# A change to a kernel

A Trainium2 kernel in raw Bass for eight cores. Each change is traced through the code before it is run; then its result is given, and at the end why.

## The inputs

The reference program's inputs, by name, type and shape, before any split over the cores:

~~~text
L0_attn_x: float32 [4, 2048, 2048]
L0_attn_wq: float32 [2048, 2048]
L0_attn_bq: float32 [2048]
L0_attn_wk: float32 [2048, 2048]
L0_attn_bk: float32 [2048]
L0_attn_wv: float32 [2048, 2048]
L0_attn_bv: float32 [2048]
L0_attn_gq: float32 [2048]
L0_attn_gk: float32 [2048]
L0_attn_w_mix: float32 [1, 5]
L0_attn_wo: float32 [2048, 2048]
L0_attn_bo: float32 [2048]
L0_ffn_w1: float32 [5632, 2048]
L0_ffn_w2: float32 [5632, 2048]
L0_ffn_w3: float32 [2048, 5632]
~~~

## The kernel

This version passes the check below. Parts that the changes do not touch are left out, as marked.

~~~python
import math
import numpy as np
import ml_dtypes
import concourse.bass as bass
import concourse.mybir as mybir
from concourse.bass_utils import run_bass_kernel_spmd
from contextlib import ExitStack
F32 = mybir.dt.float32
BF16 = mybir.dt.bfloat16
AX = mybir.AxisListType
ALU = mybir.AluOpType
ACT = mybir.ActivationFunctionType
L = 2048
DM = 2048
H = 16
HD = 128
HID = 5632
# ... lines 18 to 21 left out
EPS_FFN = 1e-8
CH_SHIFTS = [0, 1, 2, 4, 8]
def compute_seq_shifts(num_shifts, max_len=2048):
# ... lines 25 to 30 left out
    else:
        positive = sorted(set((max(1, round(math.exp(math.log(max_s) * i / (half - 1)))) for i in range(half))))
        while len(positive) < half:
# ... lines 34 to 40 left out
            if not new_vals:
                v = positive[-1] + 1
                while len(positive) + len(new_vals) < half and v <= max_s:
# ... lines 44 to 51 left out
SEQ_SHIFTS = compute_seq_shifts(16, 2048)
NS = len(SEQ_SHIFTS)
DUP = 48
# ... lines 55 to 60 stand in the diff
    for si, s in enumerate(SEQ_SHIFTS):
        for t in range(8):
            use.setdefault(((t - s) // 8, (t - s) % 8), []).append((si, t))
    out = []
    for o in sorted({o for o, _ in use}):
# ... lines 66 to 72 stand in the diff
            out.append((o, tps[base], [use[(o, tp)] for tp in tps[base:base + m]]))
            base += m
    return out
GROUPS = key_groups()
NG = len(GROUPS)
OFFS = sorted({g[0] for g in GROUPS})
def row_of(o):
    r = DUP + (o if o >= -DUP else o + 256)
    assert 0 <= r and r + 128 <= NW
# ... lines 82 to 92 left out
_c = 0
# ... lines 94 to 98 left out
NCH = _c
SWAPS = [S for S in range(1, 20) if STRIPS[S][3] != STRIPS[S - 1][3]]
NU = 8 * NSTRIP
NQ0 = 160
# ... lines 103 to 106 left out
S_OF = {(s[0], s[1], s[3]): i for i, s in enumerate(STRIPS)}
DV_N, AC_N, SQ_N = {}, {}, {}
for _u in range(NU):
# ... lines 110 to 119 left out
for _u in range(NU):
# ... lines 121 to 126 left out
def feed_table():
# ... lines 128 to 132 left out
    for tb in range(1, 8):
        for q in range(4):
            per.setdefault(tb - 1, []).append(("X", 0, tb, q))
    for tb in range(8):
        for q in range(4):
            per.setdefault(8 * SWAPS[0] - 7 + tb, []).append(("X", 1, tb, q))
    for S in range(1, NSTRIP):
# ... lines 140 to 142 left out
        for i in range(len(STRIPS[S][2])):
            if S <= 20:
                at = fu - 7 + i if i < 6 else fu - 1
            else:
                at = fu - 8 + i
            per.setdefault(at, []).append(("W", S, i))
    out = []
    for at in sorted(per):
# ... lines 151 to 153 left out
FEED = feed_table()
NF = len(FEED)
# ... lines 156 to 163 left out
PAIRS = [(gi, bi, si, t) for gi, g in enumerate(GROUPS) for bi, prs in enumerate(g[2]) for (si, t) in prs]
NP = len(PAIRS)
# ... lines 166 to 170 left out
    for _i in range(NP):
        if _st >= 1 and not by_dve(_i):
            PROD[(_st, _i)] = len(PROD)
GP = [0]
for _g in GROUPS:
    GP.append(GP[-1] + sum(len(x) for x in _g[2]))
RUNS = []
GR = [0]
# ... lines 179 to 181 left out
        for _i in range(0, len(_bt), 2):
# ... lines 183 to 187 left out
NR = len(RUNS)
assert sum(r[4] for r in RUNS) == NP
# ... lines 190 to 194 left out
SC_FROM = [8 * (max(S_OF[("K", st, 0)], S_OF[("K", st, 1)], S_OF[("Q", st, 0)]) + 1) + 1 for st in range(4)]
AV_FROM = [8 * (max(S_OF[("V", st, 0)], S_OF[("V", st, 1)]) + 1) + 1 for st in range(4)]
def make_plan():
# ... lines 198 to 206 left out
    while nu < NU:
# ... lines 208 to 254 left out
        if u is not None:
# ... lines 256 to 258 left out
    assert pos == len(BG) and not trq
    return slots, av_end
PLAN, AV_END = make_plan()
NSLOT = len(PLAN)
SLOT_OF = {s["u"]: v for v, s in enumerate(PLAN) if s["u"] is not None}
SM_SLOT = {}
for _v, _s in enumerate(PLAN):
    for _i in range(*_s["bg"]):
        if BG[_i][0] == "sma":
            SM_SLOT[BG[_i][1]] = _v
TR_N = {}
for _s in PLAN:
# ... lines 271 to 296 stand in the diff
FW_N = {f: i for i, f in enumerate(FW)}
GC = 4
def ap(t, off, dims, p0=0, np_=128):
    a = t.ap()
    return bass.AP(tensor=a.tensor, offset=a.offset + p0 * a.ap[0][0] + off,
                   ap=[[a.ap[0][0], np_]] + [list(d) for d in dims])
def dap(t_ap, off, dims):
    return bass.AP(tensor=t_ap.tensor, offset=off, ap=[list(d) for d in dims])
def build_nc(debug=False):
    nc = bass.Bass("TRN2", target_bir_lowering=False)
    ins = {}
    for nm, shp in [
# ... lines 309 to 311 left out
        ("bq", [DM]), ("bk", [DM]), ("bv", [DM]), ("bo", [DM]), ("gq", [DM]), ("gk", [DM]),
        ("wmix", [1, 5]), ("w1", [44, 128, 2048]), ("w2", [44, 128, 2048]), ("w3", [44, 128, 2048]),
        ("cid", [128, 128]), ("cones", [128, 128]),
    ]:
        ins[nm] = nc.dram_tensor(nm, shp, F32, kind="ExternalInput").ap()
    y_out = nc.dram_tensor("y", [8, 128, 2048], F32, kind="ExternalOutput").ap()
    k_h = nc.dram_tensor("k_h", [4, 8, NW, 512], F32).ap()
    v_h = nc.dram_tensor("v_h", [4, 8, NW, 512], F32).ap()
    rk_h = nc.dram_tensor("rk_h", [NW, 8], F32).ap()
    xs_h = nc.dram_tensor("xs_h", [2, 8, 128, 4096], BF16).ap()
    ao_h = nc.dram_tensor("ao_h", [2, 128, 4096], F32).ap()
    p_h = nc.dram_tensor("p_h", [4, 8, 128, 512], F32).ap()
# ... lines 324 to 326 left out
    def sb(name, cols, dt=F32, at=None):
        nb = cols * (2 if dt == BF16 else 4)
        if at is None:
            at = o[0]
            o[0] += (nb + 31) // 32 * 32
            assert o[0] <= top, name
        return nc.alloc_sbuf_tensor_at(name, [128, cols], dt, offset=at)
    ident = sb("ident", 128)
# ... lines 335 to 341 stand in the diff
    rr = sb("rr", 24)
    rt = sb("rt", 24)
    rkg = sb("rkg", len(OFFS) * 8)
    rmat = sb("rmat", 128)
    mx = sb("mx", 32)
    lnst = sb("lnst", 8 * 24, at=o_gacc)
    lnmv = sb("lnmv", 16, at=o_gacc + 8 * 24 * 4)
    lnrs = sb("lnrs", 16, at=o_gacc + 8 * 24 * 4 + 64)
    lnst2 = sb("lnst2", 8 * 24, at=o_gacc + 1024)
    lnmv2 = sb("lnmv2", 16, at=o_gacc + 1024 + 768)
    lnrs2 = sb("lnrs2", 16, at=o_gacc + 1024 + 768 + 64)
    xs = sb("xs", 32768, BF16)
    o_acc = o[0]
    acc = sb("acc", 16384)
    ab = [sb("ab0", 4096, at=o_acc), sb("ab1", 4096, at=o_acc + 49152)]
    kv = sb("kv", 6144, at=o_acc + 16384)
    cst = sb("cst", 2048, at=o_acc + 40960)
    o_w = o[0]
    ws = sb("ws", RW * 1024, BF16)
    o_stg = o[0]
    stg = sb("stg", 2048)
    ev = sb("ev", 1024)
    pad = sb("pad", 544)
    o_sc = o[0]
    sc = sb("sc", 2048)
    gam = sb("gam", 2048)
    fw = sb("fw", 4096, at=o_sc)
    q12 = [sb("q12_%d" % i, 2048, BF16, at=o_w + 2048 * s) for i, s in enumerate((10, 12, 16, 18))]
    qa = sb("qa", 1024, BF16, at=o_w + 2048 * 14)
# ... lines 371 to 376 stand in the diff
    pair = es.enter_context(nc.psum_tensor("pair", [128, 1024], F32))
    bank += [pair[:, 0:512], pair[:, 512:1024]]
# ... lines 379 to 384 stand in the diff
    pe_u = sem("pe_u")
    pe_w = sem("pe_w")
# ... lines 387 to 389 left out
    dv_q = sem("dv_q")
    k_st = [[sem("k_st%d%d" % (st, b)) for b in range(2)] for st in range(4)]
# ... lines 392 to 398 stand in the diff
    gam_ld = [sem("gam_ld%d" % i) for i in range(GB)]
# ... lines 400 to 406 stand in the diff
    dv_r = sem("dv_r")
    ac_r = sem("ac_r")
# ... lines 409 to 413 left out
    pe_tr = sem("pe_tr")
    ac_tr = sem("ac_tr")
    dv_tr = sem("dv_tr")
# ... lines 417 to 419 left out
    dv_xr = sem("dv_xr")
# ... lines 421 to 437 left out
    def wait_unit(e, u):
        e.wait_ge(pe_w if PU[u][0] == "w" else pe_u, PU[u][1])
# ... lines 440 to 442 left out
        elif u in DV_N:
# ... lines 444 to 449 left out
        kind, st, _, half, tb = unit(u)
# ... lines 451 to 472 left out
    def bank_of(u):
        return bank[bank_no(u)]
    def bank_before(u):
        return next((w for w in range(u - 1, max(u - 8, -1), -1) if bank_no(w) == bank_no(u)), None)
    def cst_ap(i, off=0, dims=None):
        dims = dims or [[1, 512]]
        return ap(cst, i * 512 + off, dims) if i < 4 else ap(sc, 1536 + off, dims)
    def xs_ap(tb, lo, j, n=1):
        return ap(xs, tb * 4096 + lo * 2048 + j * 128, [[1, 128 * n]])
    def w_ap(ci, lo):
# ... lines 483 to 490 stand in the diff
    def piece_dst(k, lo):
        f = FEED[k]
        if f[0] == "W":
# ... lines 494 to 505 stand in the diff
    Q_CNT = {st: 16 * (st + 1) for st in range(4)}
    BV_CNT = {0: 48, 1: 80, 2: 80, 3: 80}
# ... lines 508 to 511 left out
    def _(e):
# ... lines 513 to 517 left out
        def proj(u):
            kind, st, js, half, tb = unit(u)
            S = u // 8
            if bank_before(u) is not None:
                wait_evac(e, bank_before(u))
                if u == NL0:
                    e.wait_ge(dv_p, 4 * NP)
            bk = bank_of(u)
            if u >= NQ0:
                p = (u - NQ0) // 32
                need = max(TR_N[(s_, t_)] for s_ in PARTS[p] for t_ in range(8)) + 1
                if need > st_["tr"]:
                    e.wait_ge(dv_tr, need)
                    st_["tr"] = need
            n = len(js)
            for i, j in enumerate(js):
# ... lines 534 to 537 left out
                elif S in SWAPS and j == 0:
# ... lines 539 to 543 left out
                if tb == 7 and LASTW[S]:
                    m.then_inc(pe_w, 1)
                elif i == n - 1:
                    m.then_inc(pe_u, 1)
        def tr_ao(st, tb):
            n = TR_N[(st, tb)]
            if n == TR_BEFORE:
                e.wait_ge(dv_g, 2)
            elif n == 0:
# ... lines 553 to 569 stand in the diff
            for ds in range(4):
                n = NTR0 + 4 * tb + ds
                e.wait_ge(dv_tr, n - 1)
                for h in range(4):
                    m = e.transpose(bank[6 + n % 2][:, h * 128:(h + 1) * 128],
                                    ap(acc, ds * 4096 + tb * 512 + h * 128, [[1, 128]]), ident[:])
                m.then_inc(pe_tr, 1)
        XB = (2, 3)
        YB = (4, 5)
        def first(c, q):
            w, hf = q % 2, q // 2
            bk = bank[(YB if w else XB)[hf]]
            if c == 0:
                if w == 0:
                    e.wait_ge(dv_tr, NTR0 + 16 + 16 * hf)
                wait_evac(e, NU - 6 + ((YB if w else XB)[hf] - (NU - 6) % 6) % 6)
            elif w == 0:
                e.wait_ge(ac_sg, 2 * (c - 1) + hf + 1)
            else:
                e.wait_ge(dv_mu, 2 * (c - 1) + hf + 1)
            for j in range(16):
                if hf == 0 and j % 8 == 0:
                    e.wait_ge(dv_fq, FW_N[(w, c, j // 8)] + 1)
                qw = ap(q12[(2 * c + w) % 4], j * 128, [[1, 128]])
                e.matmul(bk, qw, ap(xs, hf * 16384 + j * 128, [[4096, 4], [1, 128]]),
                         start=(j == 0), stop=False)
                m = e.matmul(bk, qw, ap(xs, hf * 16384 + 2048 + j * 128, [[4096, 4], [1, 128]]),
# ... lines 597 to 599 left out
        def second(g):
            e.wait_ge(dv_fq, FW_N[(2, GC * g + GC - 1, 1)] + 1)
            for tb in range(8):
                if tb % 4 == 0:
                    e.wait_ge(dv_sl, 2 * (GC * g + GC - 1) + tb // 4 + 1)
                for ds in range(4):
                    n = g * 32 + tb * 4 + ds
                    bk = bank[G2[n % 4]]
                    if n >= 4:
# ... lines 609 to 615 stand in the diff
                                 ap(q3[c % 4], ds * 512, [[1, 512]]), start=(i == 0), stop=False)
                        m = e.matmul(bk, ap(sth[c % 5], 1024 + tb * 128, [[1, 128]]),
# ... lines 618 to 620 left out
        for v in range(NSLOT + 2):
            u = PLAN[v]["u"] if v < NSLOT else None
            if u is not None:
                proj(u)
            if v == NSLOT:
                first(0, 0)
            if v == NSLOT + 1:
                first(0, 1)
            if v == S_GAM:
# ... lines 630 to 636 stand in the diff
            tb = v - (NSLOT - 8) - 2
            if 0 <= tb < 8:
                tr_x2(tb)
# ... lines 640 to 645 stand in the diff
    @bl.vector
    def _(e):
        vs = {"p": 0}
        def self_p(val):
            if val > vs["p"]:
                e.wait_ge(dv_p, val)
                vs["p"] = val
        def evac(u):
# ... lines 654 to 656 left out
            if kind == "K":
# ... lines 658 to 662 left out
                e.tensor_tensor(eb, bk, cst_ap(t_), ALU.add).then_inc(dv_ev, 1)
            elif kind == "Q":
                wait_unit(e, u)
                wait_ev(e, u)
                if tb == 0:
                    for t_ in (1, 2, 3):
                        e.wait_ge(cst_ld[t_], Q_CNT[st])
                    if st >= 2:
                        e.wait_ge(dv_s, (st - 1) * NR)
                e.tensor_tensor(eb, bk, ap(cst, 512, [[1, 512]]), ALU.add).then_inc(dv_ev, 1)
                e.drain(fusable=True)
# ... lines 674 to 676 left out
                e.drain(fusable=True)
# ... lines 678 to 680 left out
                for ci in range(1, 5):
                    e.drain(fusable=True)
                    e.scalar_tensor_tensor(qm, ap(pad, 8 - CH_SHIFTS[ci], [[136, 4], [1, 128]]),
                                           wm[:, ci:ci + 1], qm, ALU.mult, ALU.add)
                e.drain(fusable=True)
                e.tensor_tensor(qm, qm, ap(cst, 1536, [[128, 4], [1, 128]]), ALU.mult).then_inc(dv_q, 1)
            elif u >= NL0:
# ... lines 688 to 692 left out
                e.tensor_tensor(acc_ap(ds, tb), bk, acc_ap(ds, tb), ALU.add).then_inc(dv_ev, 1)
                e.wait_ge(x_ld[u % 2], 16 * (i // 2 + 1))
                e.drain(fusable=True)
                e.tensor_tensor(acc_ap(ds, tb), acc_ap(ds, tb), eb, ALU.add).then_inc(dv_xr, 1)
                if tb == 0:
                    e.wait_ge(bo_ld, 16 * (ds + 1))
                e.drain(fusable=True)
# ... lines 700 to 706 stand in the diff
            e.tensor_tensor(xs_ap(tb, 1, j0, 4), bank[6 + n % 2], xs_ap(tb, 0, j0, 4),
# ... lines 708 to 714 stand in the diff
            if i == 0:
                e.wait_ge(dv_q, 8 * st + 8)
            if i == GR[gi]:
# ... lines 718 to 724 stand in the diff
        last_av = {}
        def attend(st, i):
            gi, bi, si, t = PAIRS[i]
            n = st * NP + i
            r = (4 + st) * NG + gi
# ... lines 730 to 734 left out
            if i == GP[gi]:
# ... lines 736 to 740 left out
            if (st, i) in PROD:
                k = PROD[(st, i)]
                e.wait_ge(ac_pr, k + 1)
                dst = ap(ab[st % 2], t * 512, [[1, 512]])
                e.tensor_tensor(dst, dst, bank[4 + k % 2], ALU.add).then_inc(dv_p, 1)
                return
# ... lines 747 to 753 stand in the diff
        def rmix():
            e.wait_ge(rk_ld, RK_CNT)
            e.wait_ge(ac_r, 1)
            e.tensor_scalar(rt[:, 0:8], rr[:, 16:24], SCALE, None, ALU.mult)
            e.drain(fusable=True)
            for si, s in enumerate(SEQ_SHIFTS):
                t0 = 0
                while t0 < 8:
                    of, tp = (t0 - s) // 8, (t0 - s) % 8
                    n = min(8 - t0, 8 - tp)
                    e.tensor_tensor(ap(rmat, t0 * 16 + si, [[16, n]]), rt[:, t0:t0 + n],
                                    ap(rkg, OFFS.index(of) * 8 + tp, [[1, n]]), ALU.mult)
                    t0 += n
        def soft_a(st):
            s3 = ap(sc, st * 512, [[64, 8], [16, 4], [1, 16]])
            e.drain(fusable=True)
            e.tensor_tensor(s3, s3, ap(rmat, 0, [[16, 8], [0, 4], [1, 16]]), ALU.mult)
            e.drain(fusable=True)
            s2 = ap(sc, st * 512, [[16, 32], [1, 16]])
            e.tensor_reduce(mx[:, 0:32], s2, AX.X, ALU.max)
            e.drain(fusable=True)
            e.tensor_tensor(s2, s2, ap(mx, 0, [[1, 32], [0, 16]]), ALU.subtract).then_inc(dv_sm, 1)
        def soft_b(st):
            s2 = ap(sc, st * 512, [[16, 32], [1, 16]])
            e.wait_ge(ac_ex, st + 1)
            e.drain(fusable=True)
            e.tensor_reduce(mx[:, 0:32], s2, AX.X, ALU.add)
            e.drain(fusable=True)
            e.reciprocal(mx[:, 0:32], mx[:, 0:32])
            e.drain(fusable=True)
            e.tensor_tensor(s2, s2, ap(mx, 0, [[1, 32], [0, 16]]), ALU.mult).then_inc(dv_sb, 1)
        def stats(tb, st_t, mv_t, rs_t, done):
            e.drain(fusable=True)
            for ds in range(4):
                e.bn_stats(st_t[:, tb * 24 + ds * 6: tb * 24 + ds * 6 + 6], acc_ap(ds, tb))
            e.drain(fusable=True)
            e.bn_aggr(mv_t[:, 2 * tb:2 * tb + 2], st_t[:, tb * 24:tb * 24 + 24])
            e.drain(fusable=True)
            e.tensor_scalar(rs_t[:, 2 * tb:2 * tb + 1], mv_t[:, 2 * tb + 1:2 * tb + 2], EPS_LN, None, ALU.add)
            e.drain(fusable=True)
            e.reciprocal(rs_t[:, 2 * tb:2 * tb + 1], rs_t[:, 2 * tb:2 * tb + 1]).then_inc(done, 1)
        def norm(tb, mv_t, rs_t, ready, done):
            e.wait_ge(ready, tb + 1)
            a4 = ap(acc, tb * 512, [[4096, 4], [1, 512]])
            e.drain(fusable=True)
            e.tensor_scalar(a4, a4, mv_t[:, 2 * tb:2 * tb + 1], rs_t[:, 2 * tb + 1:2 * tb + 2],
                            ALU.subtract, ALU.mult).then_inc(done, 1)
        def quant(f):
            w, c, h = FW[f]
            dst = ap((q12[(2 * c + w) % 4] if w < 2 else q3[c % 4]), h * 1024, [[1, 1024]])
            src = ap(fw, (f % 4) * 1024, [[1, 1024]])
            e.wait_ge(fw_ld[f % 4], 16 * (f // 4 + 1))
            if w < 2 and c >= 2:
                e.wait_ge(pe_g1, 4 * (c - 1))
            if w == 2 and c >= 4:
                e.wait_ge(pe_g2, 32 * (c // 4))
            if f == 0:
# ... lines 811 to 822 stand in the diff
            e.tensor_tensor(sig[hf][:, 0:512], sig[hf][:, 0:512], bank[(4, 5)[hf]], ALU.mult).then_inc(dv_mu, 1)
        def hid_low(c, hf):
            e.wait_ge(ac_sh, 2 * c + hf + 1)
            e.tensor_tensor(ap(sth[c % 5], 1024 + hf * 512, [[1, 512]]), sig[hf][:, 0:512],
                            ap(sth[c % 5], hf * 512, [[1, 512]]), ALU.subtract).then_inc(dv_sl, 1)
        def add2(g, tb):
            for ds in range(4):
# ... lines 830 to 833 left out
                e.tensor_tensor(acc_ap(ds, tb), bank[(0, 1, 6, 7)[n % 4]], acc_ap(ds, tb),
                                ALU.add).then_inc(dv_ad, 1)
# ... lines 836 to 838 left out
        for v in range(NSLOT + 3):
            pu = PLAN[v - 1]["u"] if 1 <= v <= NSLOT else None
            u = PLAN[v]["u"] if v < NSLOT else None
# ... lines 842 to 852 stand in the diff
            if 1 <= v <= NSLOT:
                for st, tb in PLAN[v - 1]["tr"]:
                    tr_low(TR_N[(st, tb)], tb, 4 * st)
            tb = v - (NSLOT - 8) - 3
            if 0 <= tb < 8:
                for ds in range(4):
                    tr_low(NTR0 + 4 * tb + ds, tb, 4 * ds)
            if u is not None:
                for k in FEEDS[u]:
                    low(k)
            tb = v - (NSLOT - 8) - 1
            if 0 <= tb < 8:
                stats(tb, lnst, lnmv, lnrs, dv_ln)
            if u is not None and NSLOT - 16 + 2 <= v < NSLOT - 16 + 6:
                quant(v - (NSLOT - 16 + 2))
            if v == S_SSQ:
                e.wait_ge(ac_sq, NKQ)
                e.tensor_reduce(rt[:, 0:24], ap(ssq, 0, [[4, 24], [1, 4]]), AX.X, ALU.add)
                e.drain(fusable=True)
                e.tensor_scalar(rt[:, 0:24], rt[:, 0:24], 1.0 / DM, EPS_RMS, ALU.mult, ALU.add)
                e.drain(fusable=True)
# ... lines 874 to 880 stand in the diff
                    if kind == "sc":
                        score(st, i)
                    elif kind == "av":
                        attend(st, i)
                    elif kind == "rmix":
                        e.wait_ge(dv_s, 4 * NR)
                        rmix()
                    elif kind == "sma":
                        soft_a(st)
                    elif kind == "smb":
                        soft_b(st)
        for c in range(44):
            if c + 1 < 44:
# ... lines 894 to 905 stand in the diff
                for tb in range(8):
                    add2(c // GC - 1, tb)
        quant(FW_N[(2, 43, 0)])
        quant(FW_N[(2, 43, 1)])
        for tb in range(8):
# ... lines 911 to 916 left out
    def _(e):
        def unit_work(u):
# ... lines 919 to 921 left out
            if kind in ("K", "Q"):
                e.wait_ge(dv_ev, DV_N[u])
                col = ((64 + tb * 4 + st) if kind == "Q" else (half * 32 + tb * 4 + st))
                if kind == "K":
                    e.dma_start(out=dap(k_h, ((st * 8 + tb) * NW + DUP + half * 128) * 512, [[512, 128], [1, 512]]),
                                in_=eb).then_inc(k_st[st][tb % 2], 16)
                    if half == 1:
                        e.dma_start(out=dap(k_h, (st * 8 + tb) * NW * 512, [[512, DUP], [1, 512]]),
                                    in_=ap(ev, (u % 2) * 512, [[1, 512]], 128 - DUP, DUP)).then_inc(k_st[st][tb % 2], 16)
                e.activation(bk, eb, ACT.Square, accum_out=ssq[:, col:col + 1]).then_inc(ac_sq, 1)
            elif u < NL0:
                wait_unit(e, u)
                wait_ev(e, u)
                e.activation(eb, bk, ACT.Copy).then_inc(ac_ev, 1)
                e.wait_ge(ac_ev, AC_N[u])
                if kind == "V":
                    dst = dap(v_h, ((st * 8 + tb) * NW + DUP + half * 128) * 512, [[512, 128], [1, 512]])
                    e.dma_start(out=dst, in_=eb).then_inc(v_st[st][tb % 2], 16)
                    if half == 1:
                        e.dma_start(out=dap(v_h, (st * 8 + tb) * NW * 512, [[512, DUP], [1, 512]]),
                                    in_=ap(ev, (u % 2) * 512, [[1, 512]], 128 - DUP, DUP)).then_inc(v_st[st][tb % 2], 16)
                else:
                    dst = dap(p_h, (st * 8 + tb) * 65536, [[512, 128], [1, 512]])
# ... lines 945 to 951 stand in the diff
                    e.wait_ge(pe_w, ci - RW + 1)
# ... lines 953 to 959 stand in the diff
                wait_unit(e, 152 + tb)
            e.activation(xs_ap(tb, 0, j0, 4), bank[6 + n % 2], ACT.Copy).then_inc(ac_tr, 1)
        def product(st, i):
# ... lines 963 to 976 stand in the diff
            e.wait_ge(ready, tb + 1)
            e.activation(rs_t[:, 2 * tb + 1:2 * tb + 2], rs_t[:, 2 * tb:2 * tb + 1], ACT.Sqrt).then_inc(done, 1)
        for k in FEEDS[-1]:
            high(k)
        for v in range(NSLOT + 3):
            pu = PLAN[v - 1]["u"] if 1 <= v <= NSLOT else None
            u = PLAN[v]["u"] if v < NSLOT else None
            if 1 <= v <= NSLOT:
                for st, tb in PLAN[v - 1]["tr"]:
                    tr_high(TR_N[(st, tb)], tb, 4 * st)
            tb = v - (NSLOT - 8) - 3
            if 0 <= tb < 8:
                for ds in range(4):
                    tr_high(NTR0 + 4 * tb + ds, tb, 4 * ds)
            if pu is not None:
# ... lines 992 to 1015 left out
            for g in GAM.get(v, []):
                e.wait_ge(gam_ld[g % GB], 16 * (g // GB + 1))
                gt = ap(gam, (g % GB) * 512, [[1, 512]])
                e.activation(gt, gt, ACT.Abs, accum_out=gacc[:, g:g + 1]).then_inc(ac_g, 1)
        for c in range(44):
            for hf in range(2):
                e.wait_ge(pe_g1, 4 * c + 2 * hf + 1)
                if c >= 1:
                    e.wait_ge(dv_sl, 2 * (c - 1) + hf + 1)
                elif hf == 0:
                    e.wait_ge(pe_w, NCH)
                    e.wait_ge(dv_bo, 32)
                e.activation(sig[hf][:, 0:512], bank[(2, 3)[hf]], ACT.Sigmoid).then_inc(ac_sg, 1)
                e.wait_ge(dv_mu, 2 * c + hf + 1)
                if c >= 5:
# ... lines 1031 to 1036 stand in the diff
    def _(e):
        for kvi in range(8):
            st = kvi % 4
            src = k_h if kvi < 4 else v_h
            for b in range(2):
                e.wait_ge((k_st if kvi < 4 else v_st)[st][b], 192)
# ... lines 1043 to 1061 stand in the diff
                w = ins[{"K": "wk", "Q": "wq", "V": "wv"}.get(kind, "wo")]
# ... lines 1063 to 1069 stand in the diff
        def x_out(half, tb):
            e.wait_ge(dv_lo, X_IDX[(half, tb, 3)] + 1)
            e.dma_start(out=dap(xs_h, (half * 8 + tb) * 524288, [[4096, 128], [1, 4096]]),
                        in_=ap(xs, tb * 4096, [[1, 4096]])).then_inc(x_sp[tb], 16)
        def x_back(S, tb):
            wait_unit(e, 8 * S - 8 + tb)
            e.wait_ge(x_sp[tb], 32)
            e.dma_start(out=ap(xs, tb * 4096, [[1, 4096]]),
                        in_=dap(xs_h, (STRIPS[S][3] * 8 + tb) * 524288, [[4096, 128], [1, 4096]])).then_inc(x_rl[tb], 16)
# ... lines 1079 to 1088 stand in the diff
            e.dma_start(out=ap(gam, (g % GB) * 512, [[1, 512]]),
                        in_=dap(ins[("w1", "w2", "w3")[g // 176]], ((g % 176) // 4) * 262144 + (g % 4) * 512,
                                [[2048, 128], [1, 512]])).then_inc(gam_ld[g % GB], 16)
        def xres(i):
            u = NL0 + i
            ds, tb = unit(u)[1], unit(u)[4]
            if i >= 2:
                e.wait_ge(dv_xr, i - 1)
            e.dma_start(out=ap(ev, (u % 2) * 512, [[1, 512]]),
                        in_=dap(ins["xn"], tb * 262144 + ds * 512, [[2048, 128], [1, 512]])).then_inc(x_ld[u % 2], 16)
        def bo_in(ds):
            if ds >= 1:
                e.wait_ge(dv_bo, 8 * ds)
            e.dma_start(out=pad[:, 0:512], in_=dap(ins["bo"], ds * 512, [[0, 128], [1, 512]])).then_inc(bo_ld, 16)
        def fw_in(f):
            w, c, h = FW[f]
            if f >= 4:
                e.wait_ge(dv_fq, f - 3)
# ... lines 1107 to 1113 stand in the diff
        e.dma_start(out=wm[:, 0:5], in_=dap(ins["wmix"], 0, [[0, 128], [1, 5]])).then_inc(c_ld, 16)
        for t_, nm in ((1, "bq"), (2, "gq"), (3, "gk")):
            tile_in(t_, nm, 0)
# ... lines 1117 to 1123 stand in the diff
        for v in range(NSLOT):
            u = PLAN[v]["u"]
            for st in range(2):
                if v == AV_END[st] + 1:
                    e.wait_ge(dv_p, (st + 1) * NP)
# ... lines 1129 to 1136 stand in the diff
                if u >= 1 and (u - 1) // 8 + 1 in SWAPS[1:]:
                    x_back((u - 1) // 8 + 1, (u - 1) % 8)
# ... lines 1139 to 1159 left out
                for k in FEEDS[u]:
                    if k + 4 < NF and u < NL0:
                        piece(k + 4)
            for g in GAM.get(v, []):
# ... lines 1164 to 1171 stand in the diff
            if u == NL0:
                for b in range(2):
                    e.wait_ge(p_st[b], 16 * (NL0 - NQ0) // 2)
                e.wait_ge(dv_p, 4 * NP)
                e.wait_ge(pe_tr, NTR0)
                for ds in range(4):
                    e.dma_start(out=ap(acc, ds * 4096, [[512, 8], [1, 512]]),
                                in_=dap(p_h, ds * 524288, [[512, 128], [65536, 8], [1, 512]])).then_inc(p_ld[ds], 16)
# ... lines 1180 to 1182 left out
            for k in (FEEDS[u] if u >= NL0 else ()):
                if k + 4 < NF:
                    piece(k + 4)
            if u == S_SSQ + 1:
# ... lines 1187 to 1191 left out
                for i, of in enumerate(OFFS):
                    e.dma_start(out=ap(rkg, i * 8, [[1, 8]]),
                                in_=dap(rk_h, row_of(of) * 8, [[8, 128], [1, 8]])).then_inc(rk_ld, 16)
            if u >= NL0:
                i = u - NL0
                if i == 12:
                    e.wait_ge(dv_g, 2)
                    for f in range(4):
                        fw_in(f)
                if i + 2 < 32:
# ... lines 1202 to 1209 stand in the diff
                        in_=ap(acc, tb * 512, [[4096, 4], [1, 512]])).then_inc(y_st, 16)
        e.wait_ge(y_st, 128)
# ... lines 1212 to 1268 left out
~~~

## The check

Each version is built for the chip and then run in the instruction-level simulator with its race detector on. The run must end, and the outputs must be finite and agree with the reference within bounds. A version can fail by a data race, a semaphore race, a deadlock, NaN or inf, wrong values, a read of memory that it has not written, or a refusal by the build. The simulator fills memory that was never written with NaN and refuses most reads of bytes that still belong to an earlier tile.

## Change 1, to the kernel above

~~~diff
--- before.py
+++ after.py
@@ -55,6 +55,8 @@
 NW = DUP + 256
 NST = 4
 RW = 22
+KVN, KVB = 3, 4
+NSTG = 12
 PARTS = [(0, 1), (2, 3)]
 def key_groups():
     use = {}
@@ -66,7 +68,7 @@
         tps = sorted(tp for oo, tp in use if oo == o)
         n = len(tps)
         assert tps == list(range(tps[0], tps[0] + n))
-        k = -(-n // 4)
+        k = -(-n // KVB)
         base = 0
         for i in range(k):
             m = (n - base + (k - i) - 1) // (k - i)
@@ -271,26 +273,34 @@
     for _k in _s["tr"]:
         TR_N[_k] = len(TR_N)
 NTR0 = len(TR_N)
-GT = 528
 GB = 4
+G3 = 24
+GT = 352 + 4 * G3
+GF = 2 * (44 - G3)
+GSTEP = 4
 GAM = {}
 _g = 0
-for _v in range(2, NSLOT - 34):
-    _busy = PLAN[_v]["u"] is not None and sum(1 for f in FEED if f[4] == PLAN[_v]["u"]) >= 8
-    for _i in range(0 if _busy else 4):
+for _v in range(2, NSLOT - 20):
+    _u = PLAN[_v]["u"]
+    _busy = _u is not None and sum(1 for f in FEED if f[4] == _u) >= 8
+    for _i in range(0 if _busy else 4 if _v < SC_FROM[0] else 2 if _v < NQ0 else 3):
         if _g < GT:
             GAM.setdefault(_v, []).append(_g)
             _g += 1
 assert _g == GT
 S_GAM = max(max(GAM), SM_SLOT[3]) + 1
+assert S_GAM + 2 < NSLOT - 14
 TR_BEFORE = sum(len(_s["tr"]) for _s in PLAN[:S_GAM])
 AO = [k for _s in PLAN for k in _s["tr"] if k[0] < 2]
 AO_N = {k: i for i, k in enumerate(AO)}
+AB = 3
 FW = [(w, 0, h) for w in (0, 1) for h in (0, 1)]
 for _c in range(44):
     if _c + 1 < 44:
         FW += [(w, _c + 1, h) for w in (0, 1) for h in (0, 1)]
-    if _c >= 1:
+    if _c == GSTEP:
+        FW += [(2, c, h) for c in range(GSTEP) for h in (0, 1)]
+    elif _c > GSTEP:
         FW += [(2, _c - 1, h) for h in (0, 1)]
 FW += [(2, 43, h) for h in (0, 1)]
 PROD_AT = {k: p for p, k in PROD.items()}
@@ -335,7 +345,7 @@
     ones = sb("ones", 128)
     wm = sb("wm", 8)
     o_gacc = o[0]
-    gacc = sb("gacc", GT)
+    gacc = sb("gacc", 528)
     gcol = sb("gcol", 4)
     th = sb("th", 8)
     ssq = sb("ssq", 96)
@@ -371,6 +381,7 @@
     sig = [sb("sig0", 512, at=o_w + 2048 * 15), pad]
     sth = [sb("sth%d" % i, 2048, BF16, at=o_w + 4096 * i) for i in range(5)]
     assert o_stg == o_w + RW * 2048
+    gam2 = sb("gam2", 4096, at=o_w + 2048 * 20)
     q3 = [sb("q3_%d" % i, 2048, BF16, at=o_w + 2048 * 20 + 4096 * i) for i in range(4)]
     es = ExitStack()
     bank = [es.enter_context(nc.psum_tensor("bank%d" % i, [128, 512], F32))[:] for i in range(6)]
@@ -379,6 +390,7 @@
     def sem(name):
         return es.enter_context(nc.semaphore(name))
     c_ld = sem("c_ld")
+    stg0_ld = [sem("stg0_ld%d" % i) for i in range(NSTG)]
     stg_ld = [sem("stg_ld%d" % i) for i in range(4)]
     ac_hi = sem("ac_hi")
     dv_lo = sem("dv_lo")
@@ -392,7 +404,7 @@
     v_st = [[sem("v_st%d%d" % (st, b)) for b in range(2)] for st in range(4)]
     p_st = [sem("p_st%d" % b) for b in range(2)]
     cst_ld = [sem("cst_ld%d" % i) for i in range(5)]
-    kv_ld = [sem("kv_ld%d" % i) for i in range(3)]
+    kv_ld = [sem("kv_ld%d" % i) for i in range(KVN)]
     dv_s = sem("dv_s")
     ac_pr = sem("ac_pr")
     dv_p = sem("dv_p")
@@ -400,7 +412,9 @@
     x_sp = [sem("x_sp%d" % i) for i in range(8)]
     x_rl = [sem("x_rl%d" % i) for i in range(8)]
     ao_st = [sem("ao_st%d" % i) for i in range(2)]
-    ao_ld = [sem("ao_ld%d" % i) for i in range(GB)]
+    ao_ld = [sem("ao_ld%d" % i) for i in range(AB)]
+    g2_ld = [sem("g2_ld%d" % i) for i in range(4)]
+    ac_g2 = sem("ac_g2")
     ac_g = sem("ac_g")
     dv_g = sem("dv_g")
     pe_g = sem("pe_g")
@@ -483,8 +497,15 @@
         return ap(ws, ((ci + 10 - NCH) % RW) * 1024 + lo * 512, [[1, 512]])
     def acc_ap(ds, tb):
         return ap(acc, ds * 4096 + tb * 512, [[1, 512]])
-    def feeds_of(u):
-        return [k for k in range(NF) if FEED[k][4] == u]
+    def stg_ap(k):
+        return ap(kv, k * 512, [[1, 512]]) if k < NSTG else ap(stg, (k % 4) * 512, [[1, 512]])
+    def wait_stg(e, k):
+        if k < NSTG:
+            e.wait_ge(stg0_ld[k], 16)
+        else:
+            e.wait_ge(stg_ld[k % 4], 16 * ((k - NSTG) // 4 + 1))
+    def ao_ap(k, off, n):
+        return ap(cst, (k % AB) * 512 + off, [[1, n]]) if k % AB < 2 else pad[:, off:off + n]
     FEEDS = {u: [] for u in range(-1, NU)}
     for k in range(NF):
         FEEDS[FEED[k][4]].append(k)
@@ -494,12 +515,12 @@
             return w_ap(CB[f[1]] + f[2], lo)
         return xs_ap(f[2], lo, 4 * f[3], 4)
     KV_CNT = {}
-    kvn = [0, 0, 0]
+    kvn = [0] * KVN
     for kvi in range(8):
         for gi, g in enumerate(GROUPS):
             r = kvi * NG + gi
-            kvn[r % 3] += 16
-            KV_CNT[r] = kvn[r % 3]
+            kvn[r % KVN] += 16
+            KV_CNT[r] = kvn[r % KVN]
     K_CST = {S: (0 if STRIPS[S][1] % 2 == 0 else 4) for S in range(12) if STRIPS[S][0] == "K"}
     Q_S = [S_OF[("Q", st, 0)] for st in range(4)]
     K_CNT = {0: (0, 16), 1: (4, 16), 2: (0, 32), 3: (4, 32)}
@@ -553,17 +574,16 @@
                 e.wait_ge(dv_s, 4 * NR)
             if st < 2:
                 k = AO_N[(st, tb)]
-                src, off = gam, (k % GB) * 512
-                e.wait_ge(ao_ld[k % GB], 16 * (k // GB + 1))
+                e.wait_ge(ao_ld[k % AB], 16 * (k // AB + 1))
             else:
-                src, off = ab[st % 2], tb * 512
                 if tb == 0:
                     e.wait_ge(dv_p, (st + 1) * NP)
             if n >= 2:
                 e.wait_ge(dv_tr, n - 1)
             for h in range(4):
                 m = e.transpose(bank[6 + n % 2][:, h * 128:(h + 1) * 128],
-                                ap(src, off + h * 128, [[1, 128]]), ident[:])
+                                ao_ap(AO_N[(st, tb)], h * 128, 128) if st < 2
+                                else ap(ab[st % 2], tb * 512 + h * 128, [[1, 128]]), ident[:])
             m.then_inc(pe_tr, 1)
         def tr_x2(tb):
             e.wait_ge(dv_x2, tb + 1)
@@ -609,7 +629,7 @@
                         e.wait_ge(dv_ad, n - 3)
                     elif n == 0:
                         e.wait_ge(dv_ev, NKQ + 32)
-                        e.wait_ge(dv_tr, NTR0 + 32)
+                        e.wait_ge(dv_g, 4)
                     for i in range(GC):
                         c = GC * g + i
                         e.matmul(bk, ap(sth[c % 5], tb * 128, [[1, 128]]),
@@ -630,7 +650,7 @@
                 e.wait_ge(dv_g, 1)
                 if TR_BEFORE:
                     e.wait_ge(dv_tr, TR_BEFORE)
-                e.matmul(bank[6][:, 0:3], ones[:], gcol[:, 0:3], start=True, stop=True).then_inc(pe_g, 1)
+                e.matmul(bank[6][:, 0:2], ones[:], gcol[:, 0:2], start=True, stop=True).then_inc(pe_g, 1)
             if v < NSLOT:
                 for st, tb in PLAN[v]["tr"]:
                     tr_ao(st, tb)
@@ -640,6 +660,9 @@
         for c in range(44):
             for q in range(2 if c == 0 else 0, 4):
                 first(c, q)
+            if c == GSTEP - 1:
+                e.wait_ge(dv_g, 3)
+                e.matmul(bank[6][:, 0:1], ones[:], gcol[:, 2:3], start=True, stop=True).then_inc(pe_g, 1)
             if c % GC == 0 and c > 0:
                 second(c // GC - 1)
         second(44 // GC - 1)
@@ -700,7 +723,7 @@
                 e.tensor_tensor(acc_ap(ds, tb), acc_ap(ds, tb), pad[:, 0:512], ALU.add).then_inc(dv_bo, 1)
         def low(k):
             e.wait_ge(ac_hi, k + 1)
-            e.tensor_tensor(piece_dst(k, 1), ap(stg, (k % 4) * 512, [[1, 512]]), piece_dst(k, 0),
+            e.tensor_tensor(piece_dst(k, 1), stg_ap(k), piece_dst(k, 0),
                             ALU.subtract).then_inc(dv_lo, 1)
         def tr_low(n, tb, j0):
             e.wait_ge(ac_tr, n + 1)
@@ -708,7 +731,7 @@
                             ALU.subtract).then_inc(dv_tr, 1)
         def kv_wait(kvi, gi):
             r = kvi * NG + gi
-            e.wait_ge(kv_ld[r % 3], KV_CNT[r])
+            e.wait_ge(kv_ld[r % KVN], KV_CNT[r])
         def score(st, i):
             gi, b0, si, t0, n = RUNS[i]
             r = st * NG + gi
@@ -718,7 +741,7 @@
                 kv_wait(st, gi)
             e.drain(fusable=True)
             e.tensor_tensor(pair[:, 0:512 * n], ap(ab[st % 2], t0 * 512, [[1, 512 * n]]),
-                            ap(kv, (r % 3) * 2048 + b0 * 512, [[1, 512 * n]]), ALU.mult)
+                            ap(kv, (r % KVN) * KVB * 512 + b0 * 512, [[1, 512 * n]]), ALU.mult)
             e.drain(fusable=True)
             e.tensor_reduce(ap(sc, st * 512 + t0 * 64 + si, [[64, n], [16, 4]]),
                             ap(pair, 0, [[512, n], [128, 4], [1, 128]]), AX.X, ALU.add).then_inc(dv_s, 1)
@@ -747,7 +770,7 @@
             for h in range(4):
                 dst = ap(ab[st % 2], t * 512 + h * 128, [[1, 128]])
                 m = e.scalar_tensor_tensor(
-                    dst, ap(kv, (r % 3) * 2048 + bi * 512 + h * 128, [[1, 128]]),
+                    dst, ap(kv, (r % KVN) * KVB * 512 + bi * 512 + h * 128, [[1, 128]]),
                     ap(sc, st * 512 + (t * 4 + h) * 16 + si, [[1, 1]]),
                     ap(cst, st * 512 + h * 128, [[1, 128]]) if fresh else dst, ALU.mult, ALU.add)
             m.then_inc(dv_p, 1)
@@ -811,12 +834,16 @@
                 e.wait_ge(pe_w, CB[NSTRIP - 2])
             if w == 0 and c == 1 and h == 0:
                 e.wait_ge(pe_w, NCH)
-            if w == 2 and c == 0 and h == 0:
-                e.wait_ge(dv_xr, 32)
             e.drain(fusable=True)
             e.tensor_scalar(qa[:], src, th[:, 4 + w:5 + w], None, ALU.is_lt)
             e.drain(fusable=True)
             e.scalar_tensor_tensor(dst, src, th[:, w:w + 1], qa[:], ALU.is_gt, ALU.subtract).then_inc(dv_fq, 1)
+        def thresholds(w0, n, step):
+            e.wait_ge(pe_g, step)
+            e.tensor_scalar(gcol[:, w0:w0 + n], bank[6][:, 0:n], 1.0 / (HID * DM), EPS_FFN, ALU.mult, ALU.add)
+            e.drain(fusable=True)
+            e.tensor_scalar(th[:, w0:w0 + n], gcol[:, w0:w0 + n], 0.5, None, ALU.mult)
+            e.tensor_scalar(th[:, 4 + w0:4 + w0 + n], gcol[:, w0:w0 + n], -0.5, None, ALU.mult).then_inc(dv_g, 1)
         def gate(c, hf):
             e.wait_ge(ac_sg, 2 * c + hf + 1)
             e.wait_ge(pe_g1, 4 * c + 2 * hf + 2)
@@ -842,11 +869,7 @@
             if pu is not None:
                 evac(pu)
             if v == S_GAM + 1:
-                e.wait_ge(pe_g, 1)
-                e.tensor_scalar(gcol[:, 0:3], bank[6][:, 0:3], 1.0 / (HID * DM), EPS_FFN, ALU.mult, ALU.add)
-                e.drain(fusable=True)
-                e.tensor_scalar(th[:, 0:3], gcol[:, 0:3], 0.5, None, ALU.mult)
-                e.tensor_scalar(th[:, 4:7], gcol[:, 0:3], -0.5, None, ALU.mult).then_inc(dv_g, 1)
+                thresholds(0, 2, 1)
             tb = v - (NSLOT - 8) - 2
             if 0 <= tb < 8:
                 norm(tb, lnmv, lnrs, ac_ln, dv_x2)
@@ -874,7 +897,7 @@
                 e.reciprocal(rt[:, 0:24], rt[:, 0:24]).then_inc(dv_r, 1)
             if v == S_GAM:
                 e.wait_ge(ac_g, GT)
-                e.tensor_reduce(gcol[:, 0:3], ap(gacc, 0, [[176, 3], [1, 176]]), AX.X, ALU.add).then_inc(dv_g, 1)
+                e.tensor_reduce(gcol[:, 0:2], ap(gacc, 0, [[176, 2], [1, 176]]), AX.X, ALU.add).then_inc(dv_g, 1)
             if v < NSLOT:
                 for b in range(*PLAN[v]["bg"]):
                     kind, st, i, _ = BG[b]
@@ -894,12 +917,21 @@
                 for w in (0, 1):
                     for h in (0, 1):
                         quant(FW_N[(w, c + 1, h)])
+            if c == GSTEP - 1:
+                e.wait_ge(ac_g2, GF)
+                e.tensor_reduce(gcol[:, 2:3], gacc[:, 352:GT + GF], AX.X, ALU.add).then_inc(dv_g, 1)
+            if c == GSTEP:
+                thresholds(2, 1, 2)
             gate(c, 0)
-            if c >= 1:
+            if c > GSTEP:
                 quant(FW_N[(2, c - 1, 0)])
             hid_low(c, 0)
-            if c >= 1:
+            if c > GSTEP:
                 quant(FW_N[(2, c - 1, 1)])
+            if c == GSTEP:
+                for i in range(GSTEP):
+                    quant(FW_N[(2, i, 0)])
+                    quant(FW_N[(2, i, 1)])
             gate(c, 1)
             hid_low(c, 1)
             if c % GC == 0 and c > 0:
@@ -945,7 +977,7 @@
                     e.dma_start(out=dst, in_=eb).then_inc(p_st[tb % 2], 16)
         def high(k):
             f = FEED[k]
-            e.wait_ge(stg_ld[k % 4], 16 * (k // 4 + 1))
+            wait_stg(e, k)
             if f[0] == "W":
                 ci = CB[f[1]] + f[2]
                 if ci >= RW:
@@ -953,7 +985,7 @@
             elif f[1] == 1:
                 wait_unit(e, 8 * SWAPS[0] - 8 + f[2])
                 e.wait_ge(x_sp[f[2]], 16)
-            e.activation(piece_dst(k, 0), ap(stg, (k % 4) * 512, [[1, 512]]), ACT.Copy).then_inc(ac_hi, 1)
+            e.activation(piece_dst(k, 0), stg_ap(k), ACT.Copy).then_inc(ac_hi, 1)
         def tr_high(n, tb, j0):
             e.wait_ge(pe_tr, n + 1)
             if n < NTR0:
@@ -963,14 +995,14 @@
             gi, bi, si, t = PAIRS[i]
             k = PROD[(st, i)]
             r = (4 + st) * NG + gi
-            e.wait_ge(kv_ld[r % 3], KV_CNT[r])
+            e.wait_ge(kv_ld[r % KVN], KV_CNT[r])
             e.wait_ge(dv_sb, st + 1)
             if k >= 2:
                 kst, ki = PROD_AT[k - 2]
                 e.wait_ge(dv_p, kst * NP + ki + 1)
             for h in range(4):
                 m = e.activation(bank[4 + k % 2][:, h * 128:(h + 1) * 128],
-                                 ap(kv, (r % 3) * 2048 + bi * 512 + h * 128, [[1, 128]]), ACT.Copy,
+                                 ap(kv, (r % KVN) * KVB * 512 + bi * 512 + h * 128, [[1, 128]]), ACT.Copy,
                                  scale=ap(sc, st * 512 + (t * 4 + h) * 16 + si, [[1, 1]]))
             m.then_inc(ac_pr, 1)
         def root(tb, rs_t, ready, done):
@@ -1031,6 +1063,11 @@
                     e.wait_ge(pe_g2, 32 * ((c - 5) // GC + 1))
                 e.activation(ap(sth[c % 5], hf * 512, [[1, 512]]), sig[hf][:, 0:512],
                              ACT.Copy).then_inc(ac_sh, 1)
+                if c < GSTEP:
+                    for i in range(GF * (2 * c + hf) // (2 * GSTEP), GF * (2 * c + hf + 1) // (2 * GSTEP)):
+                        e.wait_ge(g2_ld[i % 4], 16 * (i // 4 + 1))
+                        gt = ap(gam2, (i % 4) * 1024, [[1, 1024]])
+                        e.activation(gt, gt, ACT.Abs, accum_out=gacc[:, GT + i:GT + i + 1]).then_inc(ac_g2, 1)
         for tb in range(8):
             root(tb, lnrs2, dv_l2, ac_l2)
     @bl.gpsimd
@@ -1043,19 +1080,20 @@
             for gi, (of, tp0, blocks) in enumerate(GROUPS):
                 r = kvi * NG + gi
                 nb = len(blocks)
-                if r >= 3:
-                    if r - 3 < 4 * NG:
-                        e.wait_ge(dv_s, ((r - 3) // NG) * NR + GR[(r - 3) % NG + 1])
+                if r >= KVN:
+                    b = r - KVN
+                    if b < 4 * NG:
+                        e.wait_ge(dv_s, (b // NG) * NR + GR[b % NG + 1])
                     else:
-                        e.wait_ge(dv_p, ((r - 3) // NG - 4) * NP + GP[(r - 3) % NG + 1])
-                e.dma_start(out=ap(kv, (r % 3) * 2048, [[512, nb], [1, 512]]),
+                        e.wait_ge(dv_p, (b // NG - 4) * NP + GP[b % NG + 1])
+                e.dma_start(out=ap(kv, (r % KVN) * KVB * 512, [[512, nb], [1, 512]]),
                             in_=dap(src, ((st * 8 + tp0) * NW + row_of(of)) * 512,
-                                    [[512, 128], [NW * 512, nb], [1, 512]])).then_inc(kv_ld[r % 3], 16)
+                                    [[512, 128], [NW * 512, nb], [1, 512]])).then_inc(kv_ld[r % KVN], 16)
     @bl.sync
     def _(e):
         def piece(k):
             f = FEED[k]
-            if k >= 4:
+            if k >= NSTG + 4:
                 e.wait_ge(dv_lo, k - 3)
             if f[0] == "W":
                 kind, st, js, _ = STRIPS[f[1]]
@@ -1063,7 +1101,7 @@
                 src = dap(w, (st * 16 + js[f[2]]) * 65536, [[512, 128], [1, 512]])
             else:
                 src = dap(ins["xT"], (f[1] * 8 + f[2]) * 262144 + f[3] * 512, [[2048, 128], [1, 512]])
-            e.dma_start(out=ap(stg, (k % 4) * 512, [[1, 512]]), in_=src).then_inc(stg_ld[k % 4], 16)
+            e.dma_start(out=stg_ap(k), in_=src).then_inc(stg0_ld[k] if k < NSTG else stg_ld[k % 4], 16)
         def tile_in(dst_t, name, st):
             e.dma_start(out=cst_ap(dst_t),
                         in_=dap(ins[name], st * 512, [[0, 128], [1, 512]])).then_inc(cst_ld[dst_t], 16)
@@ -1079,10 +1117,19 @@
         def ao_in(k):
             st, tb = AO[k]
             e.wait_ge(ao_st[st], 16)
-            if k >= GB:
-                e.wait_ge(pe_tr, TR_N[AO[k - GB]] + 1)
-            e.dma_start(out=ap(gam, (k % GB) * 512, [[1, 512]]),
-                        in_=dap(ao_h, st * 524288 + tb * 512, [[4096, 128], [1, 512]])).then_inc(ao_ld[k % GB], 16)
+            if k >= AB:
+                e.wait_ge(pe_tr, TR_N[AO[k - AB]] + 1)
+            e.dma_start(out=ao_ap(k, 0, 512),
+                        in_=dap(ao_h, st * 524288 + tb * 512, [[4096, 128], [1, 512]])).then_inc(ao_ld[k % AB], 16)
+        def g2_in(i):
+            if i == 0:
+                e.wait_ge(pe_w, NCH)
+                e.wait_ge(dv_xr, 32)
+            if i >= 4:
+                e.wait_ge(ac_g2, i - 3)
+            e.dma_start(out=ap(gam2, (i % 4) * 1024, [[1, 1024]]),
+                        in_=dap(ins["w3"], (G3 + i // 2) * 262144 + (i % 2) * 1024,
+                                [[2048, 128], [1, 1024]])).then_inc(g2_ld[i % 4], 16)
         def gam_in(g):
             if g >= GB:
                 e.wait_ge(ac_g, g - GB + 1)
@@ -1107,7 +1154,7 @@
             e.dma_start(out=ap(fw, (f % 4) * 1024, [[1, 1024]]),
                         in_=dap(ins[("w1", "w2", "w3")[w]], c * 262144 + h * 1024,
                                 [[2048, 128], [1, 1024]])).then_inc(fw_ld[f % 4], 16)
-        for k in range(4):
+        for k in range(NSTG + 4):
             piece(k)
         e.dma_start(out=ident[:], in_=ins["cid"]).then_inc(c_ld, 16)
         e.dma_start(out=ones[:], in_=ins["cones"]).then_inc(c_ld, 16)
@@ -1117,7 +1164,7 @@
         tile_in(0, "bk", 0)
         tile_in(4, "bk", 1)
         for k in FEEDS[-1]:
-            if k + 4 < NF:
+            if NSTG + 4 <= k + 4 < NF:
                 piece(k + 4)
         for g in range(GB):
             gam_in(g)
@@ -1129,8 +1176,7 @@
                     e.dma_start(out=dap(ao_h, st * 524288, [[4096, 128], [1, 4096]]),
                                 in_=ap(ab[st], 0, [[1, 4096]])).then_inc(ao_st[st], 16)
             if v == AV_END[1] + 1:
-                e.wait_ge(ac_g, GT)
-                for k in range(GB):
+                for k in range(AB):
                     ao_in(k)
             if u is not None:
                 S, tb = u // 8, u % 8
@@ -1164,8 +1210,8 @@
                 if g + GB < GT:
                     gam_in(g + GB)
             for k in PLAN[v]["tr"]:
-                if k[0] < 2 and AO_N[k] + GB < len(AO):
-                    ao_in(AO_N[k] + GB)
+                if k[0] < 2 and AO_N[k] + AB < len(AO):
+                    ao_in(AO_N[k] + AB)
             if u is None:
                 continue
             S, tb = u // 8, u % 8
@@ -1202,8 +1248,14 @@
                     xres(i + 2)
                 if tb == 7 and st_next(u) is not None:
                     bo_in(st_next(u))
-        for f in range(4, len(FW)):
-            fw_in(f)
+        f = 4
+        for c in range(44):
+            while f < len(FW) and (c == 43 or f < FW_N[(0, c + 1, 0)] + 4):
+                fw_in(f)
+                f += 1
+            if c < GSTEP:
+                for i in range(GF * c // GSTEP, GF * (c + 1) // GSTEP):
+                    g2_in(i)
         for tb in range(8):
             e.wait_ge(dv_y, tb + 1)
             e.dma_start(out=dap(y_out, tb * 262144, [[2048, 128], [512, 4], [1, 512]]),
~~~

### Trace

1. The diff, hunk by hunk.
- Constants: `KVN, KVB = 3, 4`, `NSTG = 12`; `key_groups` divides by `KVB`.
- Gamma plan: `GT = 352 + 4 * G3` = 448, `GF = 2 * (44 - G3)` = 40, `GSTEP = 4`; new `GAM` pacing; `AB = 3`; the eight (2, 0..3, h) entries of `FW` move behind c = 4.
- SBUF: `gacc` is fixed at 528 columns; `gam2` (4096 F32) lies over `q3`.
- Semaphores: `stg0_ld` x12, `kv_ld` x KVN, `ao_ld` x3, `g2_ld` x4, `ac_g2`.
- Helpers: `stg_ap`, `wait_stg` and `ao_ap` (cst slots 0 and 1, then pad); `KV_CNT`.
- PE: `tr_ao` reads `ao_ap`; `second` waits `dv_g` 4; the matmul into bank 6 is split in two.
- Vector: `low` uses `stg_ap`; `score` and `attend` index by KVN and KVB; `thresholds`; a reduce at c = 3, w3 thresholds and eight quants at c = 4.
- ACT: `high` uses `wait_stg`; `product` indexes by KVN; Abs passes over `gam2` for c < 4.
- GpSimd: kv ring by KVN. Sync: 16 early pieces, `ao_in`, `g2_in`, and a new interleave of `fw_in` with `g2_in`.

2. The kv ring. Three slots of 4 x 512 columns make 2048 each, 6144 in all, the size of `kv`. `KVB` is 4, the divisor it replaces. Every index and count has its old value, so this part is a renaming. Closed.

3. Staging in kv. Pieces 0 to 11 occupy `ap(kv, k * 512)`, columns 0 to 6143, which fits. Pieces 12 to 15 use `stg` slots 0 to 3; `wait_stg` gives k = 12 a count of 16 and k = 16 a count of 32. Piece 16 waits `dv_lo` 13, which frees slot 0 from piece 12. Could the first key load overwrite unread staging? GpSimd first waits `k_st` to 192 on both semaphores, which needs K stores for every tb in both halves. Those need matmuls over pieces long past 11, as feed order puts the first X and W pieces ahead of later strips. The PE's exact piece waits are in the omitted lines 534 to 543. Nothing printed contradicts the order.

4. Attention output in cst and pad. `ao_in` starts at `v == AV_END[1] + 1`, behind `e.wait_ge(dv_p, (st + 1) * NP)` with st = 1, so the stage 0 and 1 reads of cst slots 0 and 1 are over. Pad was last used by the Q evacuations, earlier on Vector. Slot reuse waits `pe_tr` at `TR_N[AO[k - AB]] + 1`. Does `bo_in(0)` overwrite pad too soon? Its call is in omitted lines, but Sync waits `pe_tr` NTR0 at u == NL0 and the bo use belongs to those units. No fault is shown. Dropping the `ac_g` wait there matches the move out of gam.

5. Gamma columns. Abs sums go to columns 0 to 447 early and 448 to 487 late. The first reduce reads 0 to 351. Columns 352 to 447 are bytes 1408 to 1791. `lnst`, `lnmv` and `lnrs` end at byte 896, so the kept w3 sums survive. `lnst2` starts at 1024 and `lnrs2` ends at 1920, which does overlap, but its use after the last add follows the c = 3 reduce on Vector. `GT + GF` = 488 is below 528, and all 136 columns of the second reduce have writers.

6. `gam2` against its neighbours. It covers bytes 40960 to 57343 from `o_w`: the ws tail, `stg` and `ev`. `g2_in(0)` waits `pe_w` NCH and `dv_xr` 32, so the weights and the last residual reads are done. The first w3 quants write `q3` at c = 4, after the wait on `ac_g2` 40. Closed on layout.

7. FW order. After four initial entries, c = 0 to 3 add weights for c + 1; c = 4 adds the c = 5 weights and then (2, 0..3, h); c = 5 adds the c = 6 weights and (2, 4, h). Vector issues quants in that order, with `c > GSTEP` covering the later ones. The comprehension's c is local. The (2, 4, 0) quant waits `pe_g2` 32, which second(0) supplies at PE trip 4. Closed.

8. Sync interleave, early trips. At c = 0, f runs 4 to 7 and `fw_in(7)` waits `dv_fq` 4; then `g2_in` 0 to 9, the last waiting `ac_g2` 6. ACT trip 0 handles i 0 to 4 at hf 0 and 5 to 9 at hf 1. At c = 1, f runs 8 to 11 and i 10 to 19; at c = 2, i 20 to 29. ACT can process these because the next weights have been loaded first. The first three trips close.

9. Vector at c = 3. After the four quants of c = 4 it issues:
`e.wait_ge(ac_g2, GF)`
with GF = 40, and only then `gate(c, 0)`. Can ACT reach 40 without that gate? ACT at each (c, hf) issues Sigmoid, then `e.wait_ge(dv_mu, 2 * c + hf + 1)`, then the Copy, then the Abs loop over `range(GF * (2 * c + hf) // (2 * GSTEP), GF * (2 * c + hf + 1) // (2 * GSTEP))`.

10. The counts, by hand. (0,0) gives i 0 to 4; (1,0) gives 40*2//8 = 10 to 14; (2,1) gives 25 to 29; (3,0) gives 30 to 34; (3,1) gives 35 to 39. When ACT leaves c = 2, `ac_g2` is at most 30. The ten missing increments stand after `dv_mu` >= 7 and >= 8 in ACT's own stream. `dv_mu` rises once per `gate`: gates (0,0) to (2,1) make 6. The seventh is gate(3, 0), which Vector places behind the `ac_g2` wait.

11. Could another increment break the cycle? `ac_g2` is a new name, and its only `then_inc` is the Abs line. The printed `dv_mu` increment is the one in `gate`, and its consumers count exactly two per c. VectorE and ScalarE queues are strict FIFO by the Trainium skill's PSUM page, and each wait here holds its own engine's stream. So Vector waits for 40 while ACT at (3, 0) waits for 7 with `dv_mu` at 6. Sync then stops at `g2_in(34)`, which needs `ac_g2` 31. PE stops no later than the `dv_g` 3 wait, whose increment is behind Vector's blocked wait.

12. Remaining places. `thresholds(2, 1, 2)` at c = 4 reads bank 6 after `pe_g` 2; the PE matmul uses one moving column, and `second` waits `dv_g` 4 before it touches that bank. `th` columns 2 and 6 lie inside its 8 columns. The initial quants begin at NSLOT - 14, after S_GAM + 1 by the new assertion. No new operand is illegal, and GpSimd never touches PSUM.

13. Weighing. The layout moves of steps 3 to 6 show no earlier fault in the printed lines. The cycle of steps 9 to 11 is met on every schedule at chunk 3: Vector's w3 reduction needs sums that ACT makes only after gates Vector has not issued. The forecast is a hang.

Verdict before the run: it deadlocks (chance of passing: 3 in 100).

### Result

The version deadlocked.

~~~text
DeadlockException: Deadlock detected!
simulate(): machine quiescent with 5 timeline(s) still parked — deadlock:
  Core 0: DVE waits for ACT, ACT waits for DVE.
  Core 0: DVE is stuck at I-25230 (EventSemaphore, just before kernel.py:922): ac_g2 (Sem183) is 30 and must be >= 40. ACT I-32031 (Activation, kernel.py:1070) would add 1, but comes 3 instructions after I-32028, where ACT is stuck; 9 more instructions would add to it.
  Core 0: ACT is stuck at I-32028 (EventSemaphore, just before kernel.py:1064): dv_mu (Sem216) is 6 and must be >= 7. DVE I-25234 (TensorTensor, kernel.py:850) would add 1, but comes 4 instructions after I-25230, where DVE is stuck; 81 more instructions would add to it.
  Core 0: SP is stuck at I-35010 (EventSemaphore, just before kernel.py:1130): ac_g2 (Sem183) is 30 and must be >= 31. ACT I-32031 (Activation, kernel.py:1070) would add 1, but comes 3 instructions after I-32028, where ACT is stuck; 9 more instructions would add to it.
  Core 0: PE is stuck at I-10790 (EventSemaphore, just before kernel.py:665): dv_g (Sem185) is 2 and must be >= 3. DVE I-25231 (TensorReduce, kernel.py:922) would add 1, but comes 1 instruction after I-25230, where DVE is stuck; 1 more instruction would add to it.
  Core 0: PL is stuck at I-35541 (EventSemaphore, just after kernel.py:1089): barrier_Pool_Activation_PE_DVE_SP_gather (Sem96) is 0 and must be >= 4. ACT I-35532 (Drain, just after kernel.py:1010) would add 1, but comes 522 instructions after I-32028, where ACT is stuck; 3 more instructions would add to it.
~~~

## Trying a fix

Steps 9 to 11 found it. DVE's `ac_g2` 30 against 40 is `GF` at c = 3; ACT's `dv_mu` 6 against 7 is the missing `gate(3, 0)`. SP's 31 and PE's `dv_g` 3 follow. The reduction must come after both gates of chunk 3.

~~~diff
--- before.py
+++ after.py
@@ -918,7 +918,4 @@
                     for h in (0, 1):
                         quant(FW_N[(w, c + 1, h)])
-            if c == GSTEP - 1:
-                e.wait_ge(ac_g2, GF)
-                e.tensor_reduce(gcol[:, 2:3], gacc[:, 352:GT + GF], AX.X, ALU.add).then_inc(dv_g, 1)
             if c == GSTEP:
                 thresholds(2, 1, 2)
@@ -935,4 +932,7 @@
             gate(c, 1)
             hid_low(c, 1)
+            if c == GSTEP - 1:
+                e.wait_ge(ac_g2, GF)
+                e.tensor_reduce(gcol[:, 2:3], gacc[:, 352:GT + GF], AX.X, ALU.add).then_inc(dv_g, 1)
             if c % GC == 0 and c > 0:
                 for tb in range(8):
~~~

`gate(3, 0)` and `gate(3, 1)` bring `dv_mu` to 8, so ACT can finish all 40 sums before Vector needs them. PE has issued `first(3, q)` before its `dv_g` 3 wait, and Vector needs `pe_g` 2 only at c = 4. The w3 quants still follow `ac_g2` 40, which keeps `q3` clear of `gam2`. The remaining risk is a race or wrong value behind the hang, in the moved staging or in left-out lines. Chance of passing: 86 in 100.

The patched version passed the check.

The run confirms that the cycle is cured with the split reduction and both staging moves kept; the patched version was not run on a chip. PE still waits `dv_g` 3 right after `first(3, 3)`, so `first(4, 0)` stands behind the last Abs pass and the reduce, although the matmul into bank 6 is needed only before `second(0)`. The staging moves were not tested alone.

## Why change 1 failed

The deciding rule is in the code and the message: each engine's stream stops at its unmet wait, so a wait for a total must come after whatever its own engine owes to the increments counted. Before the change all 528 Abs sums were made in the slot loop, behind `gam_ld` waits, and reduced at `S_GAM`, before the first gate. A chip would hang too, since neither engine can pass its wait.

The trace in hindsight. The forecast was right. Steps 9 to 11 decided it, and they hold. The SP stop at `g2_in(34)` and the PE stop at `dv_g` 3 also match.

Step 1 is wrong in one detail, which does not bear on the forecast: of the eight (2, 0..3, h) entries only the six of (2, 0..2, h) move, since the old `if _c >= 1:` already put (2, 3, h) at c = 4.

Steps 3 and 4 rested partly on left-out lines: the PE's piece waits and the `bo_in` call. The failing run got past the staging and attention phases with no report, and the patched version passes with both layouts kept, which settles those doubts for the simulator. Step 12's reading of bank 6 at c = 4 was not reached in the failing version. The patched version leaves that matmul at c = 3 and runs `thresholds(2, 1, 2)` and `second(0)` as step 12 describes, with no report.

To carry over. When work is added to one engine behind a handshake inside a loop, and another engine waits for the work's total, count the increments available when that wait is issued and check that the waiting engine has already issued the handshake for the last of them.
